# A change to a kernel

A Trainium2 kernel in raw Bass. Each change is traced through the code before it is run; then its result is given, and at the end why.

## The inputs

From the reference program:

~~~python
kernel_name = 'mk_perceiver_d2_seqx_r2_b63b6f'
~~~

The reference program's inputs, by name, type and shape:

~~~text
x: float32 [2, 128, 512]
ctx_1024: float32 [2, 2048, 512]
L0_xattn_Wq: float32 [512, 1024]
L0_xattn_bq: float32 [1024]
L0_xattn_Wk: float32 [512, 1024]
L0_xattn_bk: float32 [1024]
L0_xattn_Wv: float32 [512, 1024]
L0_xattn_bv: float32 [1024]
L0_xattn_Wo: float32 [1024, 512]
L0_xattn_bo: float32 [512]
L0_xattn_ln_gamma: float32 [512]
L0_xattn_ln_beta: float32 [512]
L0_attn_Wq: float32 [512, 512]
L0_attn_Wk: float32 [512, 512]
L0_attn_Wv: float32 [512, 512]
L0_attn_Wo: float32 [512, 512]
L0_attn_Wg: float32 [512, 512]
L0_attn_Wgk: float32 [512, 16]
L0_attn_Wb: float32 [512, 16]
L0_attn_bb: float32 [16]
L0_attn_A_log: float32 [16]
L0_attn_conv_q_w: float32 [512, 4]
L0_attn_conv_k_w: float32 [512, 4]
L0_attn_conv_v_w: float32 [512, 4]
L0_attn_gnorm_w: float32 [32]
L0_attn_dt_bias: float32 [16]
L0_ffn_gate_w: float32 [8, 512]
L0_ffn_w1: float32 [8, 2048, 512]
L0_ffn_w2: float32 [8, 512, 2048]
L0_ffn_w3: float32 [8, 2048, 512]
L1_xattn_Wq: float32 [512, 512]
L1_xattn_Wkv: float32 [64, 512]
L1_xattn_Wc: float32 [512, 512]
L1_attn_Wq: float32 [512, 512]
L1_attn_bq: float32 [512]
L1_attn_Wk: float32 [512, 512]
L1_attn_bk: float32 [512]
L1_attn_Wv: float32 [512, 512]
L1_attn_bv: float32 [512]
L1_attn_Wo: float32 [512, 512]
L1_attn_bo: float32 [512]
L1_ffn_w1_w: float32 [2048, 512]
L1_ffn_w1_s: float32 [2048]
L1_ffn_w2_w: float32 [2048, 512]
L1_ffn_w2_s: float32 [2048]
L1_ffn_h1_w: float32 [2048, 2048]
L1_ffn_h1_s: float32 [2048]
L1_ffn_h2_w: float32 [2048, 2048]
L1_ffn_h2_s: float32 [2048]
L1_ffn_w3_w: float32 [512, 2048]
L1_ffn_w3_s: float32 [512]
~~~

## The kernel

This version passes the check below. Parts that the changes do not touch are left out, as marked.

~~~python
from contextlib import ExitStack
import numpy as np
import concourse.bass as bass
from concourse import mybir
P = 128
B = 2
D = 512
C = D // P
T = B * P
CTX = 2048
KB = CTX // 512
KC = CTX // P
H = 16
PAIRS = H // 2
DK = D // H
TAPS = 4
E = 8
F = 2048
FQ = F // 512
# ... lines 20 to 25 left out
BLK_MOE = 5
BLK_X1 = BLK_MOE + E * FQ * 3
BLK_LIN = BLK_X1 + 2
# ... lines 29 to 38 left out
CONST_NAMES = ["ident", "le", "gt", "past", "fold", "upto", "after", "ropec", "ropes",
               "partner", "iota", "sums", "heads0", "heads1", "heads2", "heads3"]
CONST_WIDTH = {"after": DK}
CONST, NCONST = {}, 0
# ... lines 43 to 58 left out
def constants():
    r, c = np.indices((P, P))
    t = {"ident": r == c, "le": r <= c, "gt": r > c}
# ... lines 62 to 81 left out
def build(nc, x, ctxT, ctx_rows, wq, wk, wv, wo, stream, small, cols, rows, consts, out):
# ... lines 83 to 87 left out
    with ExitStack() as ctx:
        def sb(name, shape, dt=fp32):
            return ctx.enter_context(nc.sbuf_tensor(name, shape, dt))
# ... lines 91 to 95 left out
        cst = sb("cst", [P, NCONST])
# ... lines 97 to 112 left out
        psum = ctx.enter_context(nc.psum_tensor("psum", [P, 8, 512], fp32))
        def C_(name, w=P):
            return cst[:, CONST[name]:CONST[name] + w]
# ... lines 116 to 167 left out
        def need(pe, k, more_rounds=None):
            turn = 16 * (k // RING + 1)
            pe.wait_ge(blk_arrived[k % RING], turn if more_rounds is None else more_rounds * 16 + turn)
        def link(dve, ins, count=[0]):
            count[0] += 1
            ins.then_inc(v_chain, 1)
            dve.wait_ge(v_chain, count[0])
        def link_a(act, ins, count=[0]):
            count[0] += 1
            ins.then_inc(a_chain, 1)
            act.wait_ge(a_chain, count[0])
        def norm_stats_dve(dve, n):
            for b in range(B):
                ins = nc.vector.bn_stats(stats[:, b, :], x_res[:, b, :])
                if b == B - 1:
                    link(dve, ins)
            for b in range(B):
                nc.vector.bn_aggr(mv[:, b, :], stats[:, b, :]).then_inc(ln_var, 1)
            dve.wait_ge(ln_std, n + 1)
            link(dve, nc.vector.reciprocal(rstd[:, :], std[:, :]))
            for b in range(B):
                nc.vector.tensor_scalar(xn[:, b, :], x_res[:, b, :], mv[:, b, 0:1], rstd[:, b:b + 1],
                                        ALU.subtract, ALU.mult).then_inc(xn_ready, 1)
        def norm_dve(dve, n):
            norm_stats_dve(dve, n)
            norm_turned_dve(dve, n)
        def norm_turned_dve(dve, n):
            dve.wait_ge(xnT_filled, 2 * n + 1)
            nc.vector.tensor_copy(xnT[:, :, 0:P], psum[:, 0, :].rearrange("p (c t) -> p c t", c=C)).then_inc(xnT_v, 1)
        def norm_std_act(act, n):
            act.wait_ge(ln_var, 2 * n + 2)
            nc.scalar.activation(std[:, :], mv[:, :, 1], ACT.Sqrt, bias=epst[:, 0:1]).then_inc(ln_std, 1)
        def norm_act(act, n):
            norm_std_act(act, n)
            norm_turned_act(act, n)
# ... lines 203 to 209 stand in the diff
                    last = nc.tensor.transpose(psum[:, b, c * P:(c + 1) * P], xn[:, b, c * P:(c + 1) * P], C_("ident"))
                last.then_inc(xnT_filled, 1)
            pe.wait_ge(xnT_v, n + 1)
            pe.wait_ge(xnT_a, n + 1)
        PARTS = ((0, 0), (0, 1), (1, 0))
        def lo_part(out, v, hi):
            return nc.vector.tensor_tensor(out, v, hi.bitcast(fp32), ALU.subtract)
        ctxT_sb = [[view((b * KB + kb) * C * 512, C, 512) for kb in range(KB)] for b in range(B)]
        NU = B * PAIRS
        SLOTS = 12
        cx = [[view(i * C * CTX + kb * C * 512, C, 512, one_pass=True) for kb in range(KB)] for i in range(2)]
        cx_in = [view(C * CTX + kb * C * 512, C, 512) for kb in range(KB)]
        o = B * C * CTX
        kT = [view(o + i * CTX, CTX) for i in range(2)]
        o += 2 * CTX
        pT = [view(o + h * CTX, KC, P) for h in range(2)]
        o += 2 * CTX
        attnT = view(o, PAIRS, T)
        o += PAIRS * T
        wq_sb = view(o, C, P)
        o += C * P
        W3 = 3 * P // 2
        wk_sb = [view(o + i * C * W3, C, W3, one_pass=True) for i in range(2)]
        o += 2 * C * W3
        wk_in = view(o, C, W3)
        o += C * W3
# ... lines 236 to 294 left out
        def pv_bank(j):
            return 7 if j < NU - 1 else 4
        def project_k(pe, n, kb):
# ... lines 298 to 300 left out
            bank = psum[:, kv_bank(n, item), :]
            w = slice(0, P) if kb < KB // 2 else slice(P // 2, W3)
            for wp, xp in ((0, 0), (1, 0), (0, 1)):
# ... lines 304 to 307 left out
                for c in range(C):
# ... lines 309 to 312 left out
                    last = nc.tensor.matmul(bank, wk_sb[wp][:, c, w], cx[xp][kb][:, c, :],
# ... lines 314 to 319 left out
        def project_v(pe, g, parts=range(2)):
            m, i, n = g // 8, g % 8, g // 4
            item = f"v{g % 4}"
            bank = psum[:, kv_bank(n, item), :]
# ... lines 324 to 327 left out
            for q in parts:
                kc = 2 * i + q
                for wp, xp in ((0, 0), (1, 0), (0, 1)):
                    for c in range(C):
                        if c % 2 == 0:
                            pe.wait_ge(ctx_lo if xp else ctx_hi, ctx_count(m // 4, kc // 4, c // 2))
                        last = nc.tensor.matmul(bank[:, q * T:(q + 1) * T], cx[xp][kc // 4][:, c, kc % 4 * P:(kc % 4 + 1) * P],
# ... lines 335 to 346 left out
        def scores(pe, j, h):
            if 2 * j + h:
                pe.wait_ge(scores_out, 2 * (2 * j + h))
            if h == 0:
                pe.wait_ge(kv_evac, kv(j, "k3"))
                pe.wait_ge(q_ready, j + 1)
            for kc in range(KC // 2):
                for half in range(2):
                    a = 64 * (h if half == 0 else 1 - h)
                    k0 = (half * KC // 2 + kc) * P
                    last = nc.tensor.matmul(psum[:, 2 * half + kc // 4, kc % 4 * P:kc % 4 * P + P], kT[j % 2][a:a + 64, k0:k0 + P],
                                            qT[a:a + 64, j % 2, half, :], start=True, stop=True)
            last.then_inc(scores_ready, 1)
        def turn_max(pe, j, h):
            if h == 0 and j + 1 < NU:
                pe.wait_ge(q_ready, j + 2)
            pe.wait_ge(smax_ready, 2 * j + h + 1)
            nc.tensor.transpose(psum[:, SIDE_BANK, 3 * P:4 * P], tmax[:, 0:P], C_("ident")).then_inc(smax_moved, 1)
        def spread_max(pe, j, h):
            pe.wait_ge(mdiag_ready, 2 * j + h + 1)
            nc.tensor.matmul(psum[:, SPREAD_BANK, 0:P], ones[:, :], mdiag[:, :], start=True, stop=True).then_inc(smax_moved, 1)
        def mix_values(pe, j):
            m = j // 2
            pe.wait_ge(kv_evac, kv(2 * m + 1, "v3"))
            for kc in range(KC):
                if kc == 0 or kc == KC // 2:
                    pe.wait_ge(exp_ready, 4 * j + 3 + (kc > 0))
                for h in range(2):
# ... lines 375 to 380 stand in the diff
                                        start=True, stop=True)
            last.then_inc(pv_done, 1)
        def out_proj(pe, b, pairs):
            for hp in pairs:
                last = nc.tensor.matmul(psum[:, OUT_BANK[b], :], attnT[:, hp, b * P:(b + 1) * P],
                                        wo_sb[hp // 4][:, hp % 4, :], start=hp == 0, stop=hp == PAIRS - 1)
            return last
        def cross0_pe(pe):
            project_k(pe, 0, 0)
            project_v(pe, 0)
            project_v(pe, 1)
            project_k(pe, 0, 1)
            project_v(pe, 2)
            project_v(pe, 3)
            pe.wait_ge(x_loaded, 32)
            norm_pe(pe, 0)
            project_q(pe, 0)
            project_k(pe, 0, 2)
            project_k(pe, 0, 3)
            pe.wait_ge(cst_loaded, 16)
            for j in range(NU - 1):
                n = j + 1
                scores(pe, j, 0)
                project_k(pe, n, 0)
                scores(pe, j, 1)
                project_q(pe, n)
                project_v(pe, 4 * n, (0,))
# ... lines 408 to 418 left out
            j = NU - 1
            scores(pe, j, 0)
            pe.wait_ge(wo_arrived, 32)
            out_proj(pe, 0, range(0, 3))
            scores(pe, j, 1)
            out_proj(pe, 0, range(3, 5))
            pe.wait_ge(head_done, NU - 1)
# ... lines 426 to 429 left out
            pe.wait_ge(scores_out, 4 * NU)
# ... lines 431 to 436 left out
            pe.wait_ge(head_done, NU)
# ... lines 438 to 462 left out
        def spread_dve(dve, j, h):
            dve.wait_ge(smax_moved, 4 * j + 2 * h + 1)
            link(dve, nc.vector.reduce_max(smax[:, :], psum[:, SIDE_BANK, 3 * P:4 * P], AX.X))
            nc.vector.tensor_scalar(mdiag, C_("ident"), smax[:, 0:1], None, ALU.mult).then_inc(mdiag_ready, 1)
# ... lines 467 to 501 left out
        def cross0_dve(dve):
# ... lines 503 to 518 left out
            for j in range(NU):
# ... lines 520 to 523 left out
                if n < NU:
# ... lines 525 to 532 left out
                if n == NU:
# ... lines 534 to 544 left out
                if j % 2 == 0 and j < NU - 2:
# ... lines 546 to 549 left out
                if n + 1 < NU:
                    split_wk_dve(dve, n + 1)
            heads_dve(dve, NU - 1)
            dve.wait_ge(x0_filled, 2)
            out_norm_dve(dve, 1)
        def split_wk_act(act, n):
# ... lines 556 to 558 left out
            nc.scalar.copy(wk_sb[0], wk_in).then_inc(wk_hi, 1)
        def split_wv_act(act, m):
            act.wait_ge(wv_arrived, m * 16 + 16)
            nc.scalar.copy(wv_sb[0], wv_in[:, :, :]).then_inc(wv_hi, 1)
        def split_ctx_act(act, b, kb):
            act.wait_ge(ctx_arrived[kb], b * 16 + 16)
            nc.scalar.copy(cx[0][kb], cx_in[kb]).then_inc(ctx_hi, 1)
# ... lines 566 to 572 left out
        def evac_v_act(act, g):
            item = f"v{g % 4}"
            act.wait_ge(kv_filled, kv(g // 4, item))
            nc.scalar.copy(vslot(g), psum[:, kv_bank(g // 4, item), :].rearrange("p (q n) -> p q n", q=2)).then_inc(kv_evac, 1)
        def scores_act(act, j, h):
# ... lines 578 to 580 left out
            for i in range(2):
                nc.scalar.copy(pT[h][:, i * KC // 2:(i + 1) * KC // 2, :].rearrange("p q t -> p (q t)"),
# ... lines 583 to 588 left out
        def cross0_act(act):
            split_wk_act(act, 0)
            for i, c in enumerate(HALVES):
                act.wait_ge(ctx_half if i else ctx_arrived[0], 16)
                nc.scalar.copy(cx[0][0][:, c, :], cx_in[0][:, c, :]).then_inc(ctx_hi, 1)
# ... lines 594 to 609 left out
            for j in range(NU):
                n = j + 1
                scores_act(act, j, 0)
                if n < NU:
                    evac_k_act(act, n, 0)
                scores_act(act, j, 1)
                if n == NU:
# ... lines 617 to 629 left out
                if j % 2 == 0 and j < NU - 2:
# ... lines 631 to 638 left out
                if n + 1 < NU:
# ... lines 640 to 756 left out
        def bank4(i):
            return psum[:, i, :].rearrange("p (a t) -> p a t", a=4)
# ... lines 759 to 785 left out
        def project_mix(pe, m, cc, c):
            if cc == c == 0:
                need(pe, BLK_MIX + m)
# ... lines 789 to 794 left out
        def turn_mix(pe, m, bank):
            pe.wait_ge(mix_silu, m + 1)
            for i in range(2):
                last = nc.tensor.matmul(psum[:, bank + i, :], C_("partner"), yc_flat[:, m * W + i * 512:m * W + (i + 1) * 512],
                                        start=True, stop=True)
            last.then_inc(turn_filled, 1)
        def tile_products(bank):
            for g in range(G):
                for a in range(NT):
                    for i in range(4):
                        k = krot[tile_rows(i), g // B, g % B, tile_rows(a)]
                        o = g % 4 * P + a * DK
                        last = nc.tensor.matmul(psum[tile_rows(i), bank + g // 4, o:o + DK], k, k, start=True, stop=True)
# ... lines 808 to 815 left out
        def place(v, bank):
            for a in range(NT):
                for i in range(4):
                    last = nc.tensor.matmul(psum[tile_rows(i), bank, a * G:(a + 1) * G], C_("ident")[:, tile_rows(a)],
                                            v.rearrange("p (b c i) -> p i c b", b=B, i=4)[:, i, :, :], start=True, stop=True)
            return last
        def mixer_pe(pe):
# ... lines 823 to 833 left out
            for k in range(2):
                nc.tensor.matmul(psum[:, k, :], fold_r[0:DK, :], past_r[0:DK, 0:DK].unsqueeze(1).to_broadcast([DK, P // 8, DK]),
                                 start=True, stop=False)
                for g in range(4 * k, 4 * k + 4):
                    h = g % B * H + 4 * (g // B)
                    last = nc.tensor.matmul(psum[:, k, g % 4 * P:g % 4 * P + P], later_g[:, h:h + 4, :], C_("upto"),
# ... lines 840 to 861 left out
            for n in range(G):
# ... lines 863 to 865 left out
                nc.tensor.matmul(psum[:, n % 4, :], C_("gt"), four(gm, n), start=True, stop=False)
# ... lines 867 to 922 left out
            for b in range(B):
                for cc in range(C):
                    nc.tensor.matmul(psum[0:H, 4 * b + 1, 0:P], C_("sums")[:, (C + cc) * H:(C + cc + 1) * H], sq[:, 1, cc, b, :],
                                     start=cc == 0, stop=False)
                pe.wait_ge(osq_ready, b + 1)
                for cc in range(C):
                    last = nc.tensor.matmul(psum[0:H, 4 * b + 1, 0:P], C_("sums")[:, cc * H:(cc + 1) * H], osq[:, b, cc, :],
                                            start=False, stop=cc == C - 1)
                last.then_inc(ms_filled, 1)
            for b in range(B):
                pe.wait_ge(rs_ready, b + 1)
                for cc in range(C):
                    last = nc.tensor.matmul(psum[:, 4 * b + 1, cc * P:(cc + 1) * P], C_(f"heads{cc}")[0:H, :], rs[0:H, b * P:(b + 1) * P],
                                            start=True, stop=True)
                last.then_inc(bc_filled, 1)
            need(pe, BLK_MIX + 4)
# ... lines 939 to 944 left out
        def evac_mix_act(act, m, cc):
# ... lines 946 to 948 left out
            nc.scalar.copy(xpad[:, n, :, TAPS - 1:], v)
            nc.scalar.activation(yc[:, n, :, :], v, ACT.Identity,
                                 scale=K_("convw", (CONV_OF[m] * C + cc) * TAPS + TAPS - 1)).then_inc(mix_evac, 1)
        def silu_mix_act(act, m):
            act.wait_ge(conv, (TAPS - 1) * C * (m + 1))
            nc.scalar.activation(yc_flat[:, m * W:(m + 1) * W], yc_flat[:, m * W:(m + 1) * W], ACT.Silu).then_inc(mix_silu, 1)
        def square_mix_act(act, i, m):
            act.wait_ge(mix_silu, m + 1)
            nc.scalar.activation(sq[:, i, :, :, :], yc[:, C * m:C * (m + 1), :, :], ACT.Square).then_inc(sq_ready, 1)
        def mixer_act(act):
            norm_act(act, 1)
            nc.scalar.copy(fold_r[0:DK, :], C_("fold")[0:DK, :]).then_inc(past_ready, 1)
            nc.scalar.copy(past_r, C_("past")).then_inc(past_ready, 1)
            nc.scalar.copy(ident_r, C_("ident")).then_inc(past_ready, 1)
            act.wait_ge(mix_z, 2)
            nc.scalar.activation(ez[:, :, :], za[:, :, :], ACT.Exp, scale=-1.0).then_inc(mix_gates, 1)
            nc.scalar.activation(alog[:, :], R_("mix_alog"), ACT.Exp).then_inc(mix_gates, 1)
            act.wait_ge(mix_gates, 2)
            nc.scalar.activation(zl[:, :, :], ez[:, :, 0:H], ACT.Ln, bias=1.0).then_inc(mix_gates, 1)
            for cc in range(C):
                evac_mix_act(act, 0, cc)
            silu_mix_act(act, 0)
            square_mix_act(act, 0, 0)
            act.wait_ge(decd_filled, 1)
            nc.scalar.activation(decd, psum[:, 0:2, :].rearrange("p k (n r) -> p (k n) r", r=DK), ACT.Exp, scale=-1.0).then_inc(decd_exp, 1)
            act.wait_ge(ss_ready, 1)
            nc.scalar.activation(nk[:, :], sk[:, :], ACT.Sqrt).then_inc(nk_ready, 1)
            for h in range(BH):
                ins = nc.scalar.activation(gm[:, h, :], C_("le"), ACT.Identity, scale=by_head(gdec[:, :, :])[:, h:h + 1])
                if h % 4 == 3:
# ... lines 979 to 989 stand in the diff
            for i in range(2):
                wait_mix_chunk(act, 3, 2 * i + 1)
                nc.scalar.activation(gsT[:, 2 * i:2 * i + 2, :, :], psum[:, 6 + i, :].rearrange("p (c b t) -> p c b t", c=2, b=B),
                                     ACT.Silu).then_inc(mix_gs, 1)
            for b in range(B):
                act.wait_ge(qk_filled, b + 1)
                heads = qk[:, b * H:(b + 1) * H, :].rearrange("p (c i) t -> p i c t", i=4)
                for i in range(4):
                    nc.scalar.copy(heads[:, i, :, :], bank4(4 * b + i)).then_inc(qk_copied, 1)
            for b in range(B):
                act.wait_ge(o_filled, b + 1)
                nc.scalar.activation(osq[:, b, :, :], bank4(4 * b), ACT.Square).then_inc(osq_ready, 1)
            for b in range(B):
                act.wait_ge(ms_filled, b + 1)
                nc.scalar.activation(oroot[0:H, b * P:(b + 1) * P], psum[0:H, 4 * b + 1, 0:P], ACT.Sqrt, bias=epst[0:H, 2:3]).then_inc(ms_root, 1)
        def conv_mix_dve(dve, m, half):
            for n in range(2):
                dve.wait_ge(mix_evac, C * m + 2 * half + n + 1)
            first = (TAPS - 1) * 2 * (2 * m + half)
            for tap in range(TAPS - 1):
                for n in range(2):
                    cc = 2 * half + n
                    w = K_("convw", (CONV_OF[m] * C + cc) * TAPS + tap)
                    if tap:
                        dve.wait_ge(conv, first + 2 * (tap - 1) + n + 1)
                    y = yc[:, C * m + cc, :, :]
                    nc.vector.scalar_tensor_tensor(y, xpad[:, C * m + cc, :, tap:tap + P], w, y, ALU.mult, ALU.add).then_inc(conv, 1)
        def rope_start_dve(dve, m, rot):
            dve.wait_ge(mix_silu, m + 1)
            nc.vector.tensor_tensor(rot.rearrange("p c b t -> p (c b) t"), yc[:, C * m:C * (m + 1), :, :].rearrange("p c b t -> p (c b) t"),
                                    per_row(C_("ropec"), C * B), ALU.mult)
        def rope_dve(dve, n, rot, bank):
            dve.wait_ge(turn_filled, n + 1)
            link(dve, nc.vector.tensor_tensor(rturn, psum[:, bank:bank + 2, :].rearrange("p a (n t) -> p (a n) t", t=P),
                                              per_row(C_("ropes"), C * B), ALU.mult))
# ... lines 1025 to 1063 left out
        def mixer_dve(dve):
# ... lines 1065 to 1077 left out
            nc.vector.tensor_tensor(later_g, per_row(C_("after", DK), BH), per_elem(by_head(gdec[:, :, :]), DK), ALU.mult).then_inc(later_g_ready, 1)
# ... lines 1079 to 1125 left out
            for b in range(B):
# ... lines 1127 to 1129 left out
                nc.vector.scalar_tensor_tensor(t1[:, :, b, :], bank4(4 * b), gcol[:, 0:1], gsT[:, :, b, :], ALU.mult, ALU.mult)
# ... lines 1131 to 1133 left out
            for b in range(B):
                dve.wait_ge(bc_filled, b + 1)
                nc.vector.tensor_tensor(yT[:, :, b * P:(b + 1) * P], bank4(4 * b + 1), t1[:, :, b, :], ALU.mult).then_inc(y_ready, 1)
            nc.vector.tensor_scalar(slots[:, :], C_("iota"), 1 - FAR_SLOT, None, ALU.add)
# ... lines 1138 to 1176 left out
        acc_upd = sem("acc_upd")
        wcur_ready = sem("wcur_ready")
        overfull_known = sem("overfull_known")
        norm_hi = sem("norm_hi")
        norm_lo = sem("norm_lo")
        sel_ready = sem("sel_ready")
        xg_filled = sem("xg_filled")
        xg_ready = sem("xg_ready")
        selT_filled = sem("selT_filled")
        selT_ready = sem("selT_ready")
        moe_hi = sem("moe_hi")
        moe_lo = sem("moe_lo")
        moe_used = sem("moe_used")
        g_silu = silu_ready
        g_hid = hid_free
        hT_filled = up_filled
        hT_hi = wcur_ready
        hT_lo = sem("hT_lo")
        y_evac = sem("y_evac")
        scatter_filled = sem("scatter_filled")
        xg_lo = sem("xg_lo")
        moe_added = sem("moe_added")
        def experts_pe(pe):
            norm_pe(pe, 2)
            for b in range(B):
                for c in range(C):
# ... lines 1203 to 1208 stand in the diff
            nc.tensor.matmul(psum[:, 7, E:3 * E], every, chosen[:, 0:1, :].to_broadcast([P, 2, E]), start=True, stop=False)
            nc.tensor.matmul(psum[:, 7, 2 * E:3 * E], every, chosen[:, 1, :], start=False, stop=False)
            nc.tensor.matmul(psum[:, 7, 0:E], C_("le"), chosen[:, 0, :], start=False, stop=False)
            nc.tensor.matmul(psum[:, 7, E:2 * E], C_("le"), chosen[:, 1, :], start=False, stop=True).then_inc(gate_filled, 1)
            pe.wait_ge(norm_lo, 1)
            for g in range(2):
                pe.wait_ge(sel_ready, g + 1)
                for i, xp in enumerate(xn_parts):
                    for c in range(C):
                        if g:
                            pe.wait_ge(xg_lo if i else xg_ready, c + 1)
                        elif i == 1 and c == C - 1:
                            pe.wait_ge(overfull_known, 1)
                        for b in range(B):
                            last = nc.tensor.matmul(psum[:, 4 * i + c, :], xp[:, b, c * P:(c + 1) * P],
                                                    sel[:, b, 4 * g:4 * g + 4, :], start=b == 0, stop=b == 1)
                        last.then_inc(xg_filled, 1)
            pe.wait_ge(overfull_known, 1)
            most = pe.value_load(overfull[0:1, 0:1], min_val=0, max_val=T)
            with pe.If(most < P + 1):
                gathered_experts_pe(pe)
            with pe.Else():
                dense_experts_pe(pe)
        def up_ready(eng, e, u, i, f):
            if f < 3:
                eng.wait_ge(up_filled, e * (6 * FQ) + (6 * u + 3 * i + f + 1))
            else:
                eng.wait_ge(blk_used, e * NEXP + (BLK_MOE + MOE_POS[u, i] + 1))
        def dense_experts_pe(pe):
            with pe.Fori(0, E) as e:
                for q, (u, i) in enumerate(MOE_ORDER):
                    k = BLK_MOE + q
                    need(pe, k, e * (NEXP // RING))
# ... lines 1242 to 1257 left out
        def gathered_experts_pe(pe):
            def turn_sel(pe):
                pe.wait_ge(sel_ready, 3)
                for e in range(E):
                    if e == 4:
                        pe.wait_ge(selT_ready, 2)
                    for b in range(B):
                        o = (e % 2) * T + b * P
                        last = nc.tensor.transpose(psum[:, 6 + e // 2 % 2, o:o + P], selw[:, b, e, :], C_("ident"))
# ... lines 1267 to 1311 left out
            def turn_hid(pe, t):
# ... lines 1313 to 1315 left out
                for f in range(4):
                    last = nc.tensor.transpose(psum[:, 4, f * P:(f + 1) * P], hsb[t % 2][:, f * P:(f + 1) * P], C_("ident"))
# ... lines 1318 to 1332 left out
        def split_hi_moe(act, p):
# ... lines 1334 to 1337 left out
            nc.scalar.copy(mwhi[p % MB], ring[k % RING][:, :]).then_inc(moe_hi, 1)
# ... lines 1339 to 1344 left out
        def experts_act(act):
# ... lines 1346 to 1349 left out
            nc.scalar.copy(xn_parts[0], xn[:, :, :]).then_inc(norm_hi, 1)
            for g in range(2):
                for c in range(C):
                    act.wait_ge(xg_filled, 8 * g + c + 1)
                    nc.scalar.copy(xg[0][:, c, 4 * g:4 * g + 4, :], bank4(c)).then_inc(xg_ready, 1)
# ... lines 1355 to 1367 left out
        def gathered_experts_act(act):
            for e in range(E):
                for q, (u, i) in enumerate(MOE_ORDER):
# ... lines 1371 to 1376 left out
                    if e == 0 and q == 1:
                        for n in range(4):
                            act.wait_ge(selT_filled, n + 1)
                            nc.scalar.copy(selT[:, 2 * n:2 * n + 2, :],
                                           psum[:, 6 + n % 2, :].rearrange("p (e t) -> p e t", e=2)).then_inc(selT_ready, 1)
                    if q in MOE_TURN:
                        act.wait_ge(hT_filled, e * FQ + MOE_TURN[q] + 1)
                        nc.scalar.copy(hT[MOE_TURN[q]][0], bank4(4)).then_inc(hT_hi, 1)
                    if q == NEXP - 1:
                        act.wait_ge(moe_used, p + 1)
                        nc.scalar.copy(yexp[:, :], psum[:, 5, :]).then_inc(y_evac, 1)
                    if p + MB < E * NEXP:
                        split_hi_moe(act, p + MB)
        def gates_dve(dve):
# ... lines 1391 to 1430 left out
            for h in range(2):
                for c in range(C):
                    dve.wait_ge(xg_filled, 8 * h + C + c + 1)
                    nc.vector.tensor_copy(xg[1][:, c, 4 * h:4 * h + 4, :], bank4(4 + c)).then_inc(xg_lo, 1)
# ... lines 1435 to 1476 left out
        def gathered_experts_dve(dve):
            nc.vector.memset(wcur[:, :], 0.0).then_inc(blk_used, MB)
            flat = lambda v: v.rearrange("p b e s -> p (b e) s")
            dve.wait_ge(sel_ready, 2)
            dve.wait_ge(acc_upd, 1)
            nc.vector.tensor_tensor(flat(selw), flat(sel).bitcast(fp32), per_elem(gt["weight"][:, :, :].rearrange("p b e -> p (b e)"), P),
                                    ALU.mult).then_inc(sel_ready, 1)
            for e in range(E):
                for q, (u, i) in enumerate(MOE_ORDER):
                    p, t = e * NEXP + q, e * FQ + u
                    if i == 1:
                        dve.wait_ge(g_silu, t + 1)
                        dve.wait_ge(moe_used, p + 1)
                        nc.vector.tensor_tensor(hsb[t % 2], ssilu[t % 2], psum[:, 2 + t % 2, :], ALU.mult).then_inc(g_hid, 1)
                    if q in MOE_TURN:
                        v = MOE_TURN[q]
                        dve.wait_ge(hT_hi, e * FQ + v + 1)
                        nc.vector.tensor_tensor(hT[v][1], bank4(4), hT[v][0].bitcast(fp32), ALU.subtract).then_inc(hT_lo, 1)
                    if p + MB < E * NEXP:
                        split_lo_moe(dve, p + MB)
            dve.wait_ge(scatter_filled, E)
            nc.vector.tensor_tensor(x_res[:, :, :], x_res[:, :, :], psum[:, 6:8, :], ALU.add).then_inc(moe_added, 1)
        qpT = view(16384, C, T)
        mem = view(17408, B, D)
        memT = view(18432, C, T)
        mkz = view(19456, B, 4, P)
        la = view(20480, B, H, P)
        laT = view(24576, B, H, P)
# ... lines 1505 to 1510 stand in the diff
        nlm = sb("nlm", [P, B, H])
        ls = sb("ls", [P, B, H])
        ctx_back = [sem(f"ctx_back{b}") for b in range(B)]
        x1_proj = sem("x1_proj")
        qp_ready = sem("qp_ready")
        pick_scores = sem("pick_scores")
        top_found = sem("top_found")
        at_found = sem("at_found")
        picked = sem("picked")
        mem_arrived = [sem(f"mem_arrived{b}") for b in range(B)]
        memT_filled = sem("memT_filled")
        memT_ready = sem("memT_ready")
        mkv_filled = sem("mkv_filled")
        mkz_ready = sem("mkz_ready")
        mv_ready = sem("mv_ready")
        la_filled = sem("la_filled")
        lm_ready = sem("lm_ready")
        la_exp = sem("la_exp")
        la_ready = sem("la_ready")
        laT_filled = sem("laT_filled")
        laT_ready = sem("laT_ready")
        x1o_filled = sem("x1o_filled")
        x1o_ready = sem("x1o_ready")
        PICK_BANK = (4, 0)
        MEM_BANK, MK_BANK, MV_BANK = (4, 0), (6, 1), (7, 2)
        X1_BANK = (5, 6)
        LA_SCALE = float(1.0 / np.sqrt(DK).astype(np.float32))
        def cross1_pe(pe):
            norm_pe(pe, 3)
            need(pe, BLK_X1)
            for ec in range(C):
                for c in range(C):
                    last = nc.tensor.matmul(psum[:, 2 + ec // 2, (ec % 2) * T:(ec % 2) * T + T],
                                            block(BLK_X1)[:, c, ec * P:(ec + 1) * P], xnT[:, c, :],
                                            start=c == 0, stop=c == C - 1)
                if ec % 2:
                    last.then_inc(x1_proj if ec == 1 else blk_used, 1)
            pe.wait_ge(qp_ready, 2)
            def pick_part(b, parts):
                for n in parts:
                    kb, c = n // C, n % C
                    last = nc.tensor.matmul(psum[:, PICK_BANK[b] + kb, :], qpT[:, c, b * P:(b + 1) * P],
                                            ctxT_sb[b][kb][:, c, :], start=c == 0, stop=c == C - 1)
                return last
            def turn_mem(b):
                pe.wait_ge(mem_arrived[b], 16)
                for c in range(C):
                    last = nc.tensor.transpose(psum[:, MEM_BANK[b], c * P:(c + 1) * P], mem[:, b, c * P:(c + 1) * P], C_("ident"))
                last.then_inc(memT_filled, 1)
            def project_mem(b):
                pe.wait_ge(memT_ready, b + 1)
                for c in range(C):
                    last = nc.tensor.matmul(psum[:, MK_BANK[b], 0:P], S_("x1_k")[:, c, :], memT[:, c, b * P:(b + 1) * P],
                                            start=c == 0, stop=c == C - 1)
                last.then_inc(mkv_filled, 1)
                for c in range(C):
                    last = nc.tensor.matmul(psum[:, MV_BANK[b], 0:DK], memT[:, c, b * P:(b + 1) * P], S_("x1_v")[:, c, :],
                                            start=c == 0, stop=c == C - 1)
                last.then_inc(mkv_filled, 1)
            def logits(b):
                pe.wait_ge(mkz_ready, b + 1)
                pe.wait_ge(mv_ready, b + 1)
                for j in range(C):
                    nc.tensor.matmul(psum[:, PICK_BANK[b] + j, :], qpT[:, j, b * P:(b + 1) * P], mkz[:, b, :, :],
                                     start=True, stop=True).then_inc(la_filled, 1)
            def turn_la(b, j):
                pe.wait_ge(la_ready, C * b + j + 1)
                for i in range(4):
                    last = nc.tensor.transpose(psum[:, PICK_BANK[b] + j, i * P:(i + 1) * P], la[:, b, 4 * j + i, :], C_("ident"))
                last.then_inc(laT_filled, 1)
            def mix_mem(b, j, out):
                pe.wait_ge(laT_ready, C * b + j + 1)
                for i in range(4):
                    last = nc.tensor.matmul(out[DK * i:DK * i + DK, :], mvt[:, b, :], laT[:, b, 4 * j + i, :], start=True, stop=True)
                return last
            def out_x1(b, c):
# ... lines 1587 to 1600 stand in the diff
            for j in range(C):
                turn_la(0, j)
# ... lines 1603 to 1619 stand in the diff
        def cross1_act(act):
            norm_act(act, 3)
            for i in range(2):
                if i == 0:
                    act.wait_ge(x1_proj, 1)
                else:
                    act.wait_ge(blk_used, BLK_X1 + 1)
                nc.scalar.copy(qpT[:, 2 * i:2 * i + 2, :], psum[:, 2 + i, :].rearrange("p (c t) -> p c t", c=2)).then_inc(qp_ready, 1)
            def copy_mem(b):
                act.wait_ge(memT_filled, b + 1)
                nc.scalar.copy(memT[:, :, b * P:(b + 1) * P], bank4(MEM_BANK[b])).then_inc(memT_ready, 1)
            def copy_mv(b):
                act.wait_ge(mkv_filled, 2 * b + 2)
                nc.scalar.copy(mvt[:, b, :], psum[:, MV_BANK[b], 0:DK]).then_inc(mv_ready, 1)
            def exp_la(b, j):
                act.wait_ge(lm_ready, C * b + j + 1)
                for i in range(4):
                    h = 4 * j + i
                    ins = nc.scalar.activation(la[:, b, h, :], psum[:, PICK_BANK[b] + j, i * P:(i + 1) * P], ACT.Exp,
                                               bias=nlm[:, b, h:h + 1], scale=LA_SCALE, accum_out=ls[:, b, h:h + 1])
                ins.then_inc(la_exp, 1)
            copy_mem(0)
            copy_mv(0)
            exp_la(0, 0)
            exp_la(0, 1)
            copy_mem(1)
            exp_la(0, 2)
            copy_mv(1)
# ... lines 1648 to 1667 stand in the diff
                nc.vector.tensor_scalar(pick[b][:, :], at8[b][:, 0:1], b * CTX, None, ALU.add).then_inc(picked, 1)
            def spread_mk(b):
                dve.wait_ge(mkv_filled, 2 * b + 1)
                nc.vector.tensor_tensor(mkz[:, b, :, :], per_row(psum[:, MK_BANK[b], 0:P], 4),
                                        per_elem(K_("headmask", 0, 4), P), ALU.mult).then_inc(mkz_ready, 1)
            def largest_la(b, j):
                dve.wait_ge(la_filled, C * b + j + 1)
                heads = slice(4 * j, 4 * j + 4)
                link(dve, nc.vector.reduce_max(lm[:, b, heads], bank4(PICK_BANK[b] + j), AX.X))
                nc.vector.tensor_scalar(nlm[:, b, heads], lm[:, b, heads], -LA_SCALE, None, ALU.mult).then_inc(lm_ready, 1)
            def scale_la(b, j):
                dve.wait_ge(la_exp, C * b + j + 1)
                heads = slice(4 * j, 4 * j + 4)
                link(dve, nc.vector.reciprocal(ls[:, b, heads], ls[:, b, heads]))
                nc.vector.tensor_tensor(la[:, b, heads, :], la[:, b, heads, :], per_elem(ls[:, b, heads], P), ALU.mult).then_inc(la_ready, 1)
            def copy_laT(b, j):
                dve.wait_ge(laT_filled, C * b + j + 1)
                nc.vector.tensor_copy(laT[:, b, 4 * j:4 * j + 4, :], bank4(PICK_BANK[b] + j)).then_inc(laT_ready, 1)
            pick_dve(0)
            spread_mk(0)
            pick_dve(1)
            for j in range(C):
                largest_la(0, j)
            scale_la(0, 0)
            spread_mk(1)
            scale_la(0, 1)
            largest_la(1, 0)
            largest_la(1, 1)
            scale_la(0, 2)
            largest_la(1, 2)
            largest_la(1, 3)
            scale_la(0, 3)
            for j in range(C):
                copy_laT(0, j)
# ... lines 1702 to 1712 stand in the diff
            link(dve, nc.vector.tensor_tensor(x_res[:, 1, :], x_res[:, 1, :], psum[:, X1_BANK[1], :], ALU.add))
        lz = view(0, 3, C, T)
        le = view(3 * C * T, 2, C, T)
        lqk = view(5 * C * T, 2, C, T)
        lkv = view(7 * C * T, C * B, P)
        lden = view(8 * C * T, C * B, P)
        lvT = view(9 * C * T, C, T)
        ly = view(10 * C * T, B, D)
        lkvs = sb("lkvs", [P, C * B])
        lks = sb("lks", [P, C * B])
        LIN_Q_BANK = (2, 3, 4, 5)
        lin_filled = sem("lin_filled")
        lmin_ready = sem("lmin_ready")
        lexp_ready = sem("lexp_ready")
        lv_ready = sem("lv_ready")
        ly_ready = sem("ly_ready")
        lgelu = sem("lgelu")
        def linear_pe(pe):
            norm_pe(pe, 4)
            for m in range(3):
                need(pe, BLK_LIN + m)
                for cc in range(C):
                    out = psum[:, LIN_Q_BANK[cc], 0:T] if m == 2 else psum[:, 4 + 2 * m + cc // 2, (cc % 2) * T:(cc % 2) * T + T]
                    if m == 2 and cc == 2:
                        pe.wait_ge(lexp_ready, 1)
                    for c in range(C):
# ... lines 1739 to 1741 left out
            need(pe, BLK_LIN + 3)
# ... lines 1743 to 1826 left out
        fsilu = view(o, 4, T)
        o += 4 * T
        fhid = view(o, 4, T)
        o += 4 * T
        fy = view(o, B, D)
        NFFN = NBLK - BLK_W12
        w_hi = sem("w_hi")
        w_lo = sem("w_lo")
        ffn_filled = sem("ffn_filled")
        ffn_act = sem("ffn_act")
        ffn_hi = sem("ffn_hi")
        ffn_lo = sem("ffn_lo")
        def split_hi(act, j, reg=None):
            k = BLK_W12 + j
            if reg is None:
                act.wait_ge(blk_arrived[k % RING], 16 * (k // RING + 1))
                if j >= 2:
                    act.wait_ge(blk_used, k - 1)
            else:
                act.wait_ge(blk_arrived[k % RING], reg * 16 + 16 * (k // RING + 1))
                act.wait_ge(blk_used, reg * RING + (k - 1))
            nc.scalar.copy(whi[j % 2], ring[k % RING][:, :]).then_inc(w_hi, 1)
        def split_lo(dve, j, reg=None):
            dve.wait_ge(w_hi, j + 1 if reg is None else reg * RING + (j + 1))
            nc.vector.tensor_tensor(wlo[j % 2], ring[(BLK_W12 + j) % RING][:, :], whi[j % 2].bitcast(fp32),
                                    ALU.subtract).then_inc(w_lo, 1)
        def parts_ready(pe, j, reg=None):
# ... lines 1854 to 1864 stand in the diff
                j, f = n // 2, n % 4
                if n % 2 == 0:
                    parts_ready(pe, j)
                    w = [v[j % 2].rearrange("p (c i n) -> p c i n", c=C, i=2) for v in (whi, wlo)]
                if n >= 4:
                    pe.wait_ge(ffn_lo, n - 3)
                for i in range(2):
                    for c in range(C):
                        for wp, xp in PARTS:
                            last = nc.tensor.matmul(psum[:, f, i * T:(i + 1) * T], w[wp][:, c, i, (n % 2) * P:(n % 2 + 1) * P],
                                                    fxT[xp][:, c, :], start=c == wp == xp == 0, stop=c == C - 1 and wp == 1)
                last.then_inc(blk_used if n % 2 else ffn_filled, 1)
            for layer, src in enumerate((heven, hodd)):
                j0 = FC // 2 + layer * FC
                with pe.Fori(0, FC // RING) as it:
                    for s in range(RING):
                        j = j0 + s
                        parts_ready(pe, j, it)
                        w = [v[j % 2].rearrange("p (c n) -> p c n", c=FC) for v in (whi, wlo)]
                        pe.wait_ge(ffn_act, it * RING + (FC * (layer + 1) + s - 3))
                        for c in range(FC):
                            if c == 0:
                                pe.wait_ge(ffn_lo, FC * (layer + 1) - 1)
                            if c == FC - 1:
                                pe.wait_ge(ffn_lo, FC * (layer + 1))
                            for wp, xp in PARTS:
                                last = nc.tensor.matmul(psum[:, 4 + s, 0:T], w[wp][:, c, :], src[xp][:, c, :],
# ... lines 1892 to 1906 left out
        def ffn_scalar(act):
            norm_std_act(act, 5)
            split_hi(act, 1)
            for b in range(B):
                act.wait_ge(xnT_filled, 2 * 5 + b + 1)
                nc.scalar.copy(fxT[0][:, :, b * P:(b + 1) * P], psum[:, b, :].rearrange("p (c t) -> p c t", c=C)).then_inc(norm_hi, 1)
# ... lines 1913 to 1918 left out
            for layer, (dst, name) in enumerate(((hodd, "h1_s"), (heven, "h2_s"))):
                j0, done = FC // 2 + layer * FC, FC * (layer + 1)
                with act.Fori(0, FC // RING) as it:
                    for s in range(RING):
# ... lines 1923 to 1928 left out
                        nc.scalar.copy(dst[0][:, ds(it * RING + s, 1), :], fhid[:, s:s + 1, :]).then_inc(ffn_hi, 1)
# ... lines 1930 to 1963 left out
        def _(sp):
# ... lines 1965 to 1984 left out
            sp.dma_start(C_("ident"), consts[:, 0:P]).then_inc(x_loaded, 16)
# ... lines 1986 to 1992 left out
            sp.dma_start(cst[:, P:], consts[:, P:]).then_inc(cst_loaded, 16)
# ... lines 1994 to 1997 left out
            for j in range(NU - 1):
                n = j + 1
                if n + 1 < NU:
# ... lines 2001 to 2010 left out
                if n == NU - 1:
# ... lines 2012 to 2015 left out
                if n + 1 < NU:
# ... lines 2017 to 2023 left out
            sp.wait_ge(kv_filled, kv(NU - 1, "v3"))
            dma_block(sp, MIX_ORDER[0], BLK_MIX)
            sp.wait_ge(pv_done, NU - 2)
            dma_block(sp, MIX_ORDER[2], BLK_MIX + 2)
            sp.wait_ge(pv_done, NU)
# ... lines 2029 to 2035 left out
            turns = (NBLK - BLK_X1) // RING
            with sp.Fori(0, turns) as i:
                for s in range(RING):
                    dma_block(sp, ds(i * RING + (BLK_X1 + s), 1), BLK_X1 + s, used=i * RING + (BLK_X1 + s - RING + 1))
            for k in range(BLK_X1 + turns * RING, NBLK):
# ... lines 2041 to 2045 left out
        def _(gp):
# ... lines 2047 to 2049 left out
            for b in range(B):
                for kb in range(KB):
                    if b == 0 and kb < 2:
                        gp.wait_ge(blk_used, BLK_X1 - 8 + 4 * kb)
# ... lines 2054 to 2061 left out
        def _(act):
# ... lines 2063 to 2069 left out
        def _(dve):
# ... lines 2071 to 2077 left out
        def _(pe):
# ... lines 2079 to 2143 left out
~~~

## The check

Each version is built for the chip and then run in the instruction-level simulator with its race detector on. The run must end, and the outputs must be finite and agree with the reference within bounds. A version can fail by a data race, a semaphore race, a deadlock, NaN or inf, wrong values, a read of memory that it has not written, or a refusal by the build. The simulator fills memory that was never written with NaN and refuses most reads of bytes that still belong to an earlier tile. The race detector takes semaphore waits and drains, with what follows from them, as order. Queue order serves between TensorE's matmuls and transposes, except in the row-tile case below; on another engine it does not order a compute instruction's write after an earlier compute instruction's read, whatever the distance. It also counts as data races, when nothing orders them, two engines on one PSUM bank and 32-partition quadrant, reads included; two matmuls from different row tiles of one tiling mode into one bank and quadrant; and two Pool instructions in which different Q7 cores both read or both write the same 16 partitions, the cores being counted from each operand's start partition. A wait on an engine's compute instruction covers its earlier compute instructions. Most reads of SBUF or PSUM bytes last written under another tensor's name are refused, padding included.

## Change 1, to the kernel above

~~~diff
--- before.py
+++ after.py
@@ -203,7 +203,13 @@
         def norm_turned_act(act, n):
             act.wait_ge(xnT_filled, 2 * n + 2)
             nc.scalar.copy(xnT[:, :, P:T], psum[:, 1, :].rearrange("p (c t) -> p c t", c=C)).then_inc(xnT_a, 1)
+        def keep_clock(pe, bank, n):
+            for _ in range(n):
+                nc.tensor.matmul(psum[:, bank, 0:T], C_("ident"), cst[:, 0:T], start=True, stop=True)
+        NORM_WAIT = {1: (12, 2), 2: (7, 3), 3: (7, 2), 4: (7, 3)}
         def norm_pe(pe, n):
+            if n in NORM_WAIT:
+                keep_clock(pe, NORM_WAIT[n][1], NORM_WAIT[n][0])
             for b in range(B):
                 pe.wait_ge(xn_ready, 2 * n + b + 1)
                 for c in range(C):
@@ -375,6 +381,8 @@
                     a = j % 2 * P + 64 * h
                     nc.tensor.matmul(psum[64 * h:64 * h + 64, pv_bank(j), 0:P], vslot(8 * m + kc // 2)[:, kc % 2, a:a + 64],
                                      pT[h][:, kc, :], start=kc == 0, stop=kc == KC - 1)
+            if j == NU - 1:
+                keep_clock(pe, 2, 10)
             pe.wait_ge(sum_ready, 2 * j + 2)
             for h in range(2):
                 last = nc.tensor.matmul(psum[64 * h:64 * h + 64, pv_bank(j), P:2 * P], ones[:, 0:64], tsum[h],
@@ -979,11 +987,11 @@
                     ins.then_inc(gm_ready, 1)
             for cc in range(C):
                 evac_mix_act(act, 1, cc)
-            silu_mix_act(act, 1)
-            square_mix_act(act, 1, 1)
             for n in range(G):
                 act.wait_ge(dec_filled, n + 1)
                 nc.scalar.activation(four(dec, n), bank4(n % 4), ACT.Exp, scale=-1.0).then_inc(dec_exp, 1)
+            silu_mix_act(act, 1)
+            square_mix_act(act, 1, 1)
             for cc in range(C):
                 evac_mix_act(act, 2, cc)
             silu_mix_act(act, 2)
@@ -1203,6 +1211,7 @@
                     last = nc.tensor.matmul(psum[:, 6, b * E:(b + 1) * E], xnT[:, c, b * P:(b + 1) * P],
                                             S_("gate")[:, c, :], start=c == 0, stop=c == C - 1)
             last.then_inc(gate_filled, 1)
+            keep_clock(pe, 3, 5)
             pe.wait_ge(gdist_ready, 1)
             chosen = gt["rest"]
             every = C_("le")[:, P - 1:P].to_broadcast([P, P])
@@ -1505,6 +1514,7 @@
         x1oT = view(28672, C, T)
         mvt = sb("mvt", [P, B, DK])
         top8 = [sb(f"top8_{b}", [P, 8]) for b in range(B)]
+        top16 = [sb(f"top16_{b}", [P, 16]) for b in range(B)]
         at8 = [sb(f"at8_{b}", [P, 8], u32) for b in range(B)]
         pick = [sb(f"pick{b}", [P, 1], u32) for b in range(B)]
         lm = sb("lm", [P, B, H])
@@ -1587,14 +1597,18 @@
                 return nc.tensor.matmul(psum[:, X1_BANK[b], :], x1oT[:, c, b * P:(b + 1) * P], block(BLK_X1 + 1)[:, c, :],
                                         start=c == 0, stop=c == C - 1)
             pe.wait_ge(ctx_back[0], KB * 16)
-            pick_part(0, range(16)).then_inc(pick_scores, 1)
+            pick_part(0, range(0, 12)).then_inc(pick_scores, 1)
+            pick_part(0, range(12, 16)).then_inc(pick_scores, 1)
             pe.wait_ge(ctx_back[1], KB * 16)
-            pick_part(1, range(0, 10))
+            pick_part(1, range(0, 8))
             turn_mem(0)
-            pick_part(1, range(10, 12))
+            pick_part(1, range(8, 10))
             project_mem(0)
+            pick_part(1, range(10, 12)).then_inc(pick_scores, 1)
             pick_part(1, range(12, 16)).then_inc(pick_scores, 1)
             logits(0)
+            pe.wait_ge(at_found, 2)
+            keep_clock(pe, 3, 7)
             turn_mem(1)
             project_mem(1)
             logits(1)
@@ -1603,17 +1617,20 @@
             for j in range(C):
                 last = mix_mem(0, j, psum[:, PICK_BANK[0], j * P:(j + 1) * P])
             last.then_inc(x1o_filled, 1)
+            need(pe, BLK_X1 + 1)
             turn_la(1, 0)
-            need(pe, BLK_X1 + 1)
             pe.wait_ge(x1o_ready, 1)
-            for c in range(C):
-                last = out_x1(0, c)
-            last.then_inc(x1_proj, 1)
+            out_x1(0, 0)
             for j in range(1, C):
                 turn_la(1, j)
+                last = out_x1(0, j)
+                if j == C - 1:
+                    last.then_inc(x1_proj, 1)
                 mix_mem(1, j - 1, psum[:, PICK_BANK[1] + j - 1, 0:P]).then_inc(x1o_filled, 1)
+            pe.wait_ge(x1o_ready, 2)
+            out_x1(1, 0)
             mix_mem(1, C - 1, psum[:, PICK_BANK[1] + C - 1, 0:P]).then_inc(x1o_filled, 1)
-            for c in range(C):
+            for c in range(1, C):
                 pe.wait_ge(x1o_ready, c + 2)
                 last = out_x1(1, c)
             last.then_inc(blk_used, 1)
@@ -1648,20 +1665,28 @@
             exp_la(0, 3)
             for j in range(C):
                 exp_la(1, j)
-            for j in range(C - 1):
+            def copy_laT(j):
+                act.wait_ge(laT_filled, C + j + 1)
+                nc.scalar.copy(laT[:, 1, 4 * j:4 * j + 4, :], bank4(PICK_BANK[1] + j)).then_inc(laT_ready, 1)
+            def copy_x1o(j):
                 act.wait_ge(x1o_filled, j + 2)
                 nc.scalar.copy(x1oT[:, j, P:T], psum[:, PICK_BANK[1] + j, 0:P]).then_inc(x1o_ready, 1)
-                if j == C - 3:
-                    act.wait_ge(laT_filled, 2 * C)
-                    nc.scalar.copy(laT[:, 1, 4 * (C - 1):, :], bank4(PICK_BANK[1] + C - 1)).then_inc(laT_ready, 1)
-            act.wait_ge(x1o_filled, C + 1)
-            nc.scalar.copy(x1oT[:, C - 1, P:T], psum[:, PICK_BANK[1] + C - 1, 0:P]).then_inc(x1o_ready, 1)
+            copy_laT(0)
+            copy_laT(1)
+            for j in range(C - 2):
+                copy_x1o(j)
+                copy_laT(j + 2)
+            copy_x1o(C - 2)
+            copy_x1o(C - 1)
         def cross1_dve(dve):
             norm_dve(dve, 3)
             def pick_dve(b):
-                dve.wait_ge(pick_scores, b + 1)
                 scores = psum[:, PICK_BANK[b]:PICK_BANK[b] + 4, :].rearrange("p a n -> p (a n)")
-                nc.vector.max(top8[b][:, :], scores).then_inc(top_found, 1)
+                dve.wait_ge(pick_scores, 2 * b + 1)
+                nc.vector.max(top16[b][:, 0:8], scores[:, 0:1536])
+                dve.wait_ge(pick_scores, 2 * b + 2)
+                link(dve, nc.vector.max(top16[b][:, 8:16], scores[:, 1536:]))
+                nc.vector.max(top8[b][:, :], top16[b][:, :]).then_inc(top_found, 1)
                 dve.wait_ge(top_found, b + 1)
                 nc.vector.max_index(at8[b][:, :], top8[b][:, :], scores).then_inc(at_found, 1)
                 dve.wait_ge(at_found, b + 1)
@@ -1702,11 +1727,8 @@
             scale_la(1, 0)
             dve.wait_ge(x1o_filled, 1)
             nc.vector.tensor_copy(x1oT[:, :, 0:P], bank4(PICK_BANK[0])).then_inc(x1o_ready, 1)
-            copy_laT(1, 0)
             for j in range(1, C):
                 scale_la(1, j)
-                if j < C - 1:
-                    copy_laT(1, j)
             dve.wait_ge(x1_proj, 2)
             nc.vector.tensor_tensor(x_res[:, 0, :], x_res[:, 0, :], psum[:, X1_BANK[0], :], ALU.add)
             dve.wait_ge(blk_used, BLK_X1 + 2)
@@ -1854,11 +1876,13 @@
             pe.wait_ge(w_hi, j + 1 if reg is None else reg * RING + (j + 1))
             pe.wait_ge(w_lo, j + 1 if reg is None else reg * RING + (j + 1))
         def ffn_pe(pe):
+            keep_clock(pe, 6, 13)
             for b in range(B):
                 pe.wait_ge(xn_ready, 2 * 5 + b + 1)
                 for c in range(C):
                     last = nc.tensor.transpose(psum[:, b, c * P:(c + 1) * P], xn[:, b, c * P:(c + 1) * P], C_("ident"))
                 last.then_inc(xnT_filled, 1)
+            keep_clock(pe, 6, 4)
             pe.wait_ge(norm_hi, B + 1)
             pe.wait_ge(norm_lo, B + 1)
             for n in range(FC):
~~~

### Trace

1. Hunks in order.
 - `keep_clock(pe, bank, n)`: n fp32 matmuls of `C_("ident")` by `cst[:, 0:T]` into `psum[:, bank, 0:256]`, with no increment.
 - `norm_pe` runs it for n=1 (12, bank 2), n=2 (7, bank 3), n=3 (7, bank 2), n=4 (7, bank 3).
 - `mix_values` for j=NU-1: 10 into bank 2.
 - `mixer_act`: silu and square of m=1 move behind the eight `dec` exps.
 - `experts_pe`: 5 into bank 3 after the gate.
 - `top16`: two [P,16] buffers.
 - `cross1_pe`: pick scores signalled twice per batch, 7 into bank 3, output projections interleaved.
 - `cross1_act`: takes all batch-1 `laT` copies.
 - `cross1_dve`: split max, batch-1 `laT` copies removed.
 - `ffn_pe`: 13 and then 4 into bank 6.

2. Operands of `keep_clock`. SBUF fp32 stationary [128,128] and moving [128,256], output 256 fp32 columns = 1 KiB, inside one bank. Who writes `cst[:, 0:256]`? Columns 0:128 come from the DMA on `x_loaded` and the rest from the one on `cst_loaded`. PE has passed `wait_ge(x_loaded, 32)` and `wait_ge(cst_loaded, 16)` in `cross0_pe` before any call. `x_loaded` 32 might not cover all of its DMAs, since lines 1965 to 1984 are left out, but `norm_pe(0)` already reads ident after the same wait. Nothing reads the junk product.

3. Each call starts with `start=True`, which clears the bank's written bits. The risks are an open group in that bank, live data there, or a reader on another engine.

4. `mix_values`, j=NU-1, bank 2. Scores of half 1 sit in banks 2 and 3. The loop waits `exp_ready` 4*(NU-1)+4 = 4*NU at kc=8, so ACT's copies out of the score banks, placed in `scores_act` before the exps, should be complete; the exp lines are left out. `pv_bank(NU-1)` is 4, so the value sums are untouched. Could `OUT_BANK[1]` be 2 and already hold a partial sum? `OUT_BANK` and lines 431 to 436 are left out; this cannot be decided. `OUT_BANK[0]` is not 2, since `out_proj(pe, 0, ...)` stays open across `scores(pe, j, 1)`, which writes banks 0 to 3.

5. `norm_pe(1)` bank 2 and `norm_pe(2)` bank 3 follow output projections read by DVE. The bank of the mixer's output is in left-out lines. The printed end of the mixer uses banks 0, 1, 4 and 5 only. `keep_clock(pe, 3, 5)` in `experts_pe` comes before the xg matmuls, and the gate uses banks 6 and 7; bank 3 is then overwritten with `start=b == 0` by the same engine.

6. `norm_pe(3)` bank 2 after the gathered experts. DVE reads `psum[:, 2 + t % 2, :]`; the last t is 31 (bank 3), and bank 2 was last read at t=30. y is bank 5, the scatter banks 6 and 7. Turning `hsb` needs that product, so bank 2's reader is behind PE; the wait itself is in left-out lines. The dense branch's banks are also left out.

7. Mixer ACT. Before: silu 1, square 1, dec exps. Now ACT waits `dec_filled` 1..8 before `mix_silu` reaches 2. If PE waited for `mix_silu` 2 (`turn_mix(1)`) before its `for n in range(G)` loop, both would stop. Printed PE lines of that loop use `C_("gt")` and `gm`, and `gm_ready` is raised earlier on ACT. Lines 840 to 861 and 867 to 922 are left out, so the place of `turn_mix(1)` is unseen. The increment order on `mix_silu` stays m = 0, 1, 2, and `sq_ready` stays 0 then 1. No fault shows.

8. Pick scores. PE increments `pick_scores` at kb=2's end and at kb=3's end: totals 1, 2 for batch 0 and 3, 4 for batch 1. DVE waits 2b+1 and 2b+2: 1, 2, 3, 4. For b=0 the first max reads banks 4, 5, 6 while PE writes bank 7; for b=1 it reads 0, 1, 2 while PE writes bank 3. There is no shared bank.
 `pick_part(1, range(8, 10))` leaves bank 2's group open across `project_mem(0)`, which writes banks 6 and 7; `range(10, 12)` then adds c=2, 3. `turn_mem(0)` writes bank 4 after `mem_arrived[0]`, so after pick 0. The groups survive.

9. Split max on values: 8 largest of 1536 and 8 largest of 512, then 8 largest of 16, equal the 8 largest of 2048. `max_index` still scans all. Is `top16[:, 0:8]` complete for the third max? `link` waits on the second max, and a wait on an engine's compute instruction covers its earlier compute instructions. The third max writes `top8[b]` under the `top_found` increment, awaited at b+1. `top16` adds 128 bytes per partition; the total cannot be formed.

10. `pe.wait_ge(at_found, 2)` then bank 3. DVE reaches pick 1 after `spread_mk(0)`, which needs `mkv_filled` 1, already given by PE; pick 1 needs `pick_scores` 4, also given. So 2 arrives, and both scans of banks 0..3 have ended. No cycle.

11. Batch-1 tail, by hand with C=4. PE `turn_la(1,0)` needs `la_ready` 5: DVE does `scale_la(1, 0)` before waiting on `x1o_filled`. `laT_filled` = 5. PE waits `x1o_ready` 1 (DVE copy). `out_x1(0,0)` opens bank 5.
 - j=1: `turn_la` bank 1, `laT_filled` 6; bank 5; `mix_mem(1,0)` waits `laT_ready` 5 from ACT `copy_laT(0)`, writes bank 0, `x1o_filled` 2.
 - ACT: `copy_laT(1)` gives 6; `copy_x1o(0)` gives `x1o_ready` 2.
 - j=2: `laT_filled` 7; `mix_mem(1,1)` needs 6, met; `x1o_filled` 3. ACT: `copy_laT(2)` gives 7, `copy_x1o(1)` gives 3.
 - j=3: `laT_filled` 8, `x1_proj` 2; `mix_mem(1,2)` needs 7; `x1o_filled` 4. ACT: `copy_laT(3)` gives 8, then `copy_x1o(2)` gives 4.
 - PE waits `x1o_ready` 2, opens bank 6, `mix_mem(1,3)` needs 8, `x1o_filled` 5, then waits 3, 4, 5.
 All are met.

12. Mixed producers on `laT_ready`: DVE gives 1..4, ACT 5..8. ACT's first needs `laT_filled` 5, which PE raises only after `mix_mem(0, 3)` waited for 4. On `x1o_ready`, ACT's first needs `x1o_filled` 2, raised after PE waited for 1. No wait can be met by the wrong engine.

13. Banks in that tail: ACT reads bank j of 0..3 while PE writes another; `mix_mem(1, j)` into bank j is behind `laT_ready` 5+j. DVE reads bank 4, then bank 5 after `x1_proj` 2, when PE writes 3 and 6. The open groups in 5 and 6 share with nobody. `norm_pe(4)` into bank 3 follows `x1o_ready` 5, so after the last ACT read.

14. `ffn_pe` bank 6: the linear block's final readers are in left-out lines. The second call precedes only PE writes of banks 0..3, then `4 + s` later on the same queue.

15. Forecast. No printed line yields a fault. The densest change, the cross1 tail, closes by count. The riskiest new access is the clock matmul into bank 3 over the batch-1 scores, closed by `pe.wait_ge(at_found, 2)`. What remains open is the moved silu against PE's order and the clock banks beside unseen output banks. A pass is expected.

Verdict before the run: it passes the check (chance of passing: 80 in 100).

### Result

The version passed the check. It also gave the right result on a Trainium2 chip.

## Why change 1 passed

A near version failed with a data race:

~~~text
PsumBankConflict: PSUM bank conflict (core 0): PE WRITE(psum) and the earlier DVE READ(psum) both use PSUM bank 5, partitions 0-31, and nothing orders them: the earlier instruction is DVE instruction #968 and engine PE is only synchronized with DVE instructions through #967.
Prior Instruction I-4246 : DVE TensorTensor wait:S[x1_proj]>=2 out=[dt.float32@x_res_set:[[1024, 128], [1, 512]]] in=[dt.float32@x_res_set:[[1024, 128], [1, 512]], dt.float32@psum_set+2560:[[4096, 128], [1, 512]]] op=AluOpType.add 
[cut]
~~~

From that version to this one:

~~~diff
--- before.py
+++ after.py
@@ -207,5 +207,5 @@
             for _ in range(n):
                 nc.tensor.matmul(psum[:, bank, 0:T], C_("ident"), cst[:, 0:T], start=True, stop=True)
-        NORM_WAIT = {1: (12, 2), 2: (7, 3), 3: (7, 2), 4: (7, 5)}
+        NORM_WAIT = {1: (12, 2), 2: (7, 3), 3: (7, 2), 4: (7, 3)}
         def norm_pe(pe, n):
             if n in NORM_WAIT:
~~~

`norm_pe(4)` now runs `keep_clock` before `pe.wait_ge(xn_ready, 2 * n + b + 1)`, so its seven matmuls may start while DVE is still finishing cross attention 1. PE gets there after `pe.wait_ge(x1o_ready, c + 2)`, whose last value is 5. ACT raises that with `copy_x1o(C - 1)`, which reads bank 3 and comes after `copy_laT(3)`, also on bank 3. The wait covers both reads. The earlier DVE and ACT reads of bank 3's logits precede `la_ready` 8, which PE awaited in `turn_la(1, 3)`.

Bank 5 has no such cover. It is `X1_BANK[0]`, read by DVE's add into `x_res[:, 0, :]` after `x1_proj` 2. PE's next wait that implies this read is `xn_ready`, behind the clock matmuls. In the near version the entry was `4: (7, 5)`. Its message names that add, `S[x1_proj]>=2`, DVE #968, bank 5, with PE ordered only through #967. The message does not print the PE instruction; the one differing line makes the clock matmul likely.

The rule, from the stated check and the Trainium skill's page on PSUM, is that two engines on one bank and quadrant need an order, whatever the data is worth. `(7, 3)` keeps to it.

The trace in hindsight. The forecast was right. Step 13 decided it: bank 3 for `norm_pe(4)` "follows `x1o_ready` 5, so after the last ACT read". It did not show why bank 5 or 6 would fail there, and the last step named the bank 3 clock after `at_found` as riskiest instead.

Step 13 is false in "when PE writes 3 and 6": after `x1_proj` 2 PE first writes bank 2 by `mix_mem(1, 2)`, then 6, 3 and 6. DVE reads bank 5, so the close stands.

Steps 4, 5, 6, 7 and 14 rested partly on left-out lines: `OUT_BANK`, the mixer's output bank, the expert banks, the place of `turn_mix(1)`, and the linear block's readers. The pass settles those doubts for the simulator, for the experts only on the branch that ran; the chip run shows only a right result.

To carry over. When filler matmuls are put before a stage's first wait, find the last reader of their bank on every other engine and check that PE has already waited past it, even though nobody uses the filler's result.
